# A change to a kernel

A Trainium2 kernel in raw Bass. Each change is traced through the code before it is run; then its result is given, and at the end why.

## The inputs

From the reference program:

~~~python
kernel_name = 'mk_xattn_ffn_d1_seqx_r4_c0eb26'
~~~

The reference program's inputs, by name, type and shape:

~~~text
x: float32 [8, 112, 512]
ctx_1024: float32 [8, 375, 256]
L0_xattn_Wq: float32 [512, 2048]
L0_xattn_Wk: float32 [256, 2048]
L0_xattn_Wv: float32 [256, 2048]
L0_xattn_Wo: float32 [2048, 512]
L0_xattn_gq: float32 [128]
L0_xattn_gk: float32 [128]
L0_ffn_W1: float32 [2048, 512]
L0_ffn_B1: float32 [2048]
L0_ffn_W2: float32 [512, 2048]
L0_ffn_B2: float32 [512]
~~~

## The kernel

This version passes the check below. Parts that the changes do not touch are left out, as marked.

~~~python
from contextlib import ExitStack
import concourse.bass as bass
from concourse import mybir
from concourse.alu_op_type import AluOpType as ALU
ACT = mybir.ActivationFunctionType
AX = mybir.AxisListType
F32 = mybir.dt.float32
F32R = mybir.dt.float32r
BF16 = mybir.dt.bfloat16
P = 128
B, SQ, SKV = 8, 112, 375
D, CD, H, DH, F = 512, 256, 16, 128, 2048
TOK = B * SQ
NT = TOK // P
G = 2
NG = H // G
NB = 4
NI = NG * B // NB
HT = NB * SQ
KT, CT = D // P, CD // P
KC = 3
KP = SKV // KC
WCH = 2 * D * F // (P * 1024)
SK = SKV + 1
PEELED = (NG - 1, NG)
GROUPS = (range(0, 4), range(4, NT))
EPS = 1e-5
QMAX = 127.0
MAGIC = 1.5 * 2.0 ** 23
LN_EXP_TABLES = 6
PRODUCTS = ((0, 0), (0, 1), (1, 0))
def wait(eng, sem, value):
    if isinstance(value, int) and value <= 0:
        return
    eng.wait_ge(sem, value)
def settle(eng, sem):
    eng.sem_inc(sem, 1)
def steps(it):
    return [(it, b) for b in range(1, NB)] + [(it + 1, 0)]
def run(eng, step, peeled=()):
    step(0, 0)
    constant = sorted({0, NI - 1, *peeled})
    for at, following in zip(constant, constant[1:] + [NI]):
        for it, b in steps(at):
            step(it, b)
        if following > at + 1:
            with eng.Fori(at + 1, following) as i:
                for it, b in steps(i):
                    step(it, b)
    step(NI, 1)
    step(NI, 2)
def lives(it, b, lag):
    return not isinstance(it, int) or 0 <= it * NB + b - lag < NI * NB
def first_of(it, value):
    return isinstance(it, int) and it == value
def region(nc, ctx, name, words):
    base = (nc.sbuf_base + 31) // 32 * 32
    ctx.enter_context(nc.sbuf_tensor(name, [P, words], F32))
    def place(part, word, shape, dt):
        return nc.alloc_sbuf_tensor_at(part, shape, dt, offset=base + 4 * word)
    return place
class Chain:
    def __init__(self, eng, sem):
        self.eng, self.sem, self.n = eng, sem, 0
    def __call__(self, ins):
        self.n += 1
        ins.then_inc(self.sem, 1)
        self.eng.wait_ge(self.sem, self.n)
def attention(nc, ctx, x, ctx_t, ctx_r, wq, wk, wv, wo, gq, gk, w12, shared):
    Y = shared.Y
    def sb(name, shape, dt=F32):
        return ctx.enter_context(nc.sbuf_tensor(name, shape, dt))
    def halves(name, shape):
        return [sb(name + part, shape, F32R) for part in ("_hi", "_lo")]
    def sem(name):
        return ctx.enter_context(nc.semaphore(name))
# ... lines 77 to 85 left out
    CTX = halves("CTX", [P, NB, KC, CD])
    WQ = halves("WQ", [P, KT, G * DH])
    WK = halves("WK", [P, CT, G * DH])
    WV = halves("WV", [P, CT, G * DH])
    WO = halves("WO", [P, G, D])
    raw_a = sb("raw_a", [P, 1024])
    raw_b = sb("raw_b", [P, 512])
    raw_ct = sb("raw_ct", [P, CT, SK])
    raw_c = sb("raw_c", [P, KC, CD])
    Q = halves("Q", [P, G, HT])
    q_square = region(nc, ctx, "q_square", G * HT)
    qsq = q_square("qsq", 0, [P, G, HT], F32)
    QSQ = [sb("QSQ_hi", [P, G, HT], F32R), q_square("QSQ_lo", 0, [P, G, HT], F32R)]
    rq = sb("rq", [P, G, NB])
    O = halves("O", [P, G, HT])
    K = [halves(f"K{s}", [P, G, SK]) for s in range(2)]
    ksq = sb("ksq", [P, G, SK])
    KSQ = halves("KSQ", [P, G, SK])
# ... lines 104 to 106 left out
    PT = [halves(f"PT{s}", [P, KC, G * SQ]) for s in range(2)]
    PC = halves("PC", [P, CT, G, HT])
    kps = [ctx.enter_context(nc.psum_tensor(f"kps{h}", [P, 512], F32)) for h in range(G)]
    sps = [ctx.enter_context(nc.psum_tensor(f"sps{h}", [P, 512], F32)) for h in range(G)]
    xps = [ctx.enter_context(nc.psum_tensor(f"xps{h}", [P, 512], F32)) for h in range(2)]
    tps = ctx.enter_context(nc.psum_tensor("tps", [P, 512], F32))
    cps = ctx.enter_context(nc.psum_tensor("cps", [P, 512], F32))
    turned = xps + sps + [tps, cps, kps[0]]
    d_x = [sem(f"d_x{j}") for j in range(NT)]
    d_g, d_a, d_b, d_ct, d_c = (sem(n) for n in ("d_g", "d_a", "d_b", "d_ct", "d_c"))
    s_const, s_eps, s_dve, s_act = sem("s_const"), sem("s_eps"), sem("s_dve"), sem("s_act")
    s_xn, s_xt, s_xh, s_xl = sem("s_xn"), sem("s_xt"), sem("s_xh"), sem("s_xl")
    s_mv, s_stat, s_g = sem("s_mv"), sem("s_stat"), sem("s_g")
    s_wa, s_wb, s_ct, s_c = sem("s_wa"), sem("s_wb"), sem("s_ct"), sem("s_c")
    p_q, p_k, p_n, p_s, p_t, p_c, p_qn, p_o, p_y = (
        sem(n) for n in ("p_q", "p_k", "p_n", "p_s", "p_t", "p_c", "p_qn", "p_o", "p_y"))
# ... lines 123 to 130 left out
    x_rows = x.rearrange("(j p) d -> p j d", p=P)
    wq_v = wq.rearrange("(k p) (g n) -> p k g n", p=P, n=G * DH)
    wk_v = wk.rearrange("(k p) (g n) -> p k g n", p=P, n=G * DH)
    wv_v = wv.rearrange("(k p) (g n) -> p k g n", p=P, n=G * DH)
    wo_v = wo.rearrange("(g h p) n -> p g h n", p=P, h=G)
    ctx_t_v = ctx_t.rearrange("b (k p) s -> b p k s", p=P)
    ctx_r_v = ctx_r.rearrange("b (c p) d -> b p c d", p=KP)
    block = ctx.enter_context(nc.Block())
    @block.sync
    def _(sp):
        def rows(js):
            for j in js:
                sp.dma_start(Y[:, j * D:(j + 1) * D], x_rows[:, j, :]).then_inc(d_x[j], 16)
        a4 = raw_a[:, :].rearrange("p (k n) -> p k n", k=KT)
        a2 = raw_a[:, :].rearrange("p (h n) -> p h n", h=G)
        b2 = raw_b[:, :].rearrange("p (k n) -> p k n", k=CT)
        def context_t(n):
            wait(sp, s_ct, 2 * n)
            sp.dma_start(raw_ct[:, :, :], ctx_t_v[n]).then_inc(d_ct, 16)
        def context(n):
            wait(sp, s_c, 2 * n)
            sp.dma_start(raw_c[0:KP, :, :], ctx_r_v[n]).then_inc(d_c, 16)
        def weights(it, b):
            before, after = (it + (NG - 1)) % NG, (it + 1) % NG
            if b == 0:
                wait(sp, s_wb, 4 * it)
                sp.dma_start(b2, wv_v[:, :, before, :]).then_inc(d_b, 16)
            if b == 1:
                wait(sp, s_wa, 4 * it)
                sp.dma_start(a2, wo_v[:, before, :, :]).then_inc(d_a, 16)
            if b == 2:
                wait(sp, s_wa, 4 * it + 2)
                sp.dma_start(a4, wq_v[:, :, after, :]).then_inc(d_a, 16)
                wait(sp, v_wm, it + 1)
                if first_of(it, NI - 1):
                    wait(sp, p_q, G * NI)
                    for c in range(WCH // 2):
                        sp.dma_start(shared.W1[:, c * 1024:(c + 1) * 1024], w12[c]).then_inc(shared.d_w1, 16)
                else:
                    sp.dma_start(wst[:, :], w12[it + 1]).then_inc(d_wm, 16)
            if b == 3:
                wait(sp, s_wb, 4 * it + 2)
                sp.dma_start(b2, wk_v[:, :, after, :]).then_inc(d_b, 16)
                if first_of(it, NI - 1):
                    wait(sp, p_k, G * NB * NI)
                    sp.dma_start(shared.X[:, :, :], x_rows).then_inc(shared.d_x, 16)
        def step(it, b):
            for half in range(2):
                if first_of(it, half * NG):
                    context(half * NB + b)
            if first_of(it, 0) and b + 1 < NB:
                context_t(b + 1)
            if first_of(it, NG - 1) or first_of(it, NG) and b == 0:
                context_t(NB + (b - 1) % NB)
            if first_of(it, 0) and b == 1:
                sp.dma_start(wst[:, :], w12[0]).then_inc(d_wm, 16)
            if not (first_of(it, 0) and b < 2 or first_of(it, NI) and b > 1):
                weights(it, b)
        rows(GROUPS[0])
        sp.dma_start(a4, wq_v[:, :, 0, :]).then_inc(d_a, 16)
        rows(GROUPS[1])
        sp.dma_start(b2, wk_v[:, :, 0, :]).then_inc(d_b, 16)
        context_t(0)
        sp.dma_start(g[:, 0:1], gq.rearrange("(p a) -> p a", a=1)).then_inc(d_g, 16)
        sp.dma_start(g[:, 1:2], gk.rearrange("(p a) -> p a", a=1)).then_inc(d_g, 16)
        run(sp, step, PEELED)
    @block.gpsimd
    def _(pool):
# ... lines 199 to 202 left out
        pool.affine_select(out=ident[:, :], in_=ident[:, :], compare_op=ALU.not_equal, fill=1.0, base=0,
                           pattern=[[-1, P]], channel_multiplier=1).then_inc(s_const, 1)
        def split(raw, hi, lo, sem_, done):
            settle(pool, n_pool)
            pool.tensor_scalar(hi, raw, 1.0, 0.0, ALU.mult, ALU.add).then_inc(sem_, 1)
            wait(pool, sem_, done + 1)
            pool.tensor_tensor(lo, raw, hi.bitcast(F32), ALU.subtract).then_inc(sem_, 1)
        def flat(t):
            return t[:, :, :].rearrange("p a b -> p (a b)")
        def split_ctx(half, b):
            n = half * NB + b
            wait(pool, d_c, 16 * (n + 1))
            if half:
                wait(pool, p_c, NB * (NG - 1) + b + 1)
            split(raw_c[0:KP].rearrange("p a b -> p (a b)"), CTX[0][0:KP, b].rearrange("p a b -> p (a b)"),
                  CTX[1][0:KP, b].rearrange("p a b -> p (a b)"), s_c, 2 * n)
        def q_squares(it):
            for h in range(G):
                wait(pool, a_qs, G * it + h + 1)
                split(qsq[:, h, :], QSQ[0][:, h, :], QSQ[1][:, h, :], g_qs, 4 * it + 2 * h)
        def k_squares(it, b):
            t = it * NB + b
            for h in range(G):
                wait(pool, a_sq, G * t + h + 1)
                wait(pool, p_n, G * t + (h + 1 - G))
                split(ksq[:, h, :], KSQ[0][:, h, :], KSQ[1][:, h, :], g_ks, 4 * t + 2 * h)
        def split_wv(it):
            wait(pool, d_b, 16 * (2 * it + 1))
            split(raw_b[:, :], flat(WV[0]), flat(WV[1]), s_wb, 4 * it)
        def split_wo(it):
            wait(pool, d_a, 16 * (2 * it + 1))
            split(raw_a[:, :], flat(WO[0]), flat(WO[1]), s_wa, 4 * it)
        def split_wq(it):
            wait(pool, d_a, 16 * (2 * it + 2))
            split(raw_a[:, :], flat(WQ[0]), flat(WQ[1]), s_wa, 4 * it + 2)
        def split_wk(it):
            wait(pool, d_b, 16 * (2 * it + 2))
            wait(pool, p_k, G * NB * it + G * NB)
            split(raw_b[:, :], flat(WK[0]), flat(WK[1]), s_wb, 4 * it + 2)
        def step(it, b):
            if lives(it, b, 0):
                if b == 0:
                    q_squares(it)
                k_squares(it, b)
                for half in range(2):
                    if first_of(it, half * NG):
                        split_ctx(half, b)
            if b == 0 and not first_of(it, 0):
                if first_of(it, NI):
                    wait(pool, p_o, G * (NI - 1))
                split_wv(it)
            if b == 1 and not first_of(it, 0):
                if first_of(it, NI):
                    wait(pool, p_y, 4 * (NI - 1))
                split_wo(it)
            if b == 2 and lives(it, b, 0):
                split_wq(it)
            if b == 3:
                split_wk(it)
                if first_of(it, NI - 1):
                    for n in range(2):
                        pool.wait_ge(v_wred, n + 1)
                        pool.partition_all_reduce(shared.wall[:, n:n + 1], wred[:, n:n + 1], P,
                                                  bass.bass_isa.ReduceOp.max).then_inc(shared.s_wall, 1)
        pool.wait_ge(d_a, 16)
        split(raw_a[:, :], flat(WQ[0]), flat(WQ[1]), s_wa, 0)
        pool.wait_ge(d_b, 16)
        split(raw_b[:, :], flat(WK[0]), flat(WK[1]), s_wb, 0)
        run(pool, step, PEELED)
    @block.tensor
    def _(pe):
        def transposes_of_x():
            pe.wait_ge(s_const, 3)
            for j in range(NT):
                pe.wait_ge(s_xn, j + 1)
                for k in range(KT):
                    ins = pe.transpose(turned[j][:, k * P:(k + 1) * P],
                                       Y[:, j * D + k * P:j * D + (k + 1) * P], ident[:, :])
                ins.then_inc(s_xt, 1)
        def q_projection(it):
            if first_of(it, 0):
                pe.wait_ge(s_xl, len(GROUPS[0]))
                pe.wait_ge(s_wa, 2)
            else:
                pe.wait_ge(s_wa, 4 * it)
                pe.wait_ge(a_lnq, it)
                wait(pe, v_olo, G * (it - 1))
# ... lines 290 to 298 left out
        def k_projection(it, b):
            t = it * NB + b
            if b == 0:
                if first_of(it, 0):
                    pe.wait_ge(s_xl, NT)
                pe.wait_ge(s_wb, 2 if isinstance(it, int) and it == 0 else 4 * it)
            pe.wait_ge(s_ct, 2 * NB * (it // NG) + 2 * b + 2)
            for h in range(G):
# ... lines 307 to 314 left out
        def scores(it, t, b, h):
            s = b % 2
            if b == 0 and h == 0:
                pe.wait_ge(v_qlo, G * it + G)
            pe.wait_ge(v_klo, G * t + h + 1)
            wait(pe, v_max, G * t + (h + 1 - G))
            for n, (st, mo) in enumerate(PRODUCTS):
                ins = pe.matmul(sps[h][0:SQ, 0:SK], Q[st][:, h, b * SQ:(b + 1) * SQ], K[s][mo][:, h, :],
                                start=(n == 0), stop=(n == 2))
            ins.then_inc(p_s, 1)
        def k_norm(t, h):
            pe.wait_ge(v_klo, G * t + h + 1)
            pe.wait_ge(g_ks, 4 * t + 2 * h + 2)
            for mo in range(2):
                ins = pe.matmul(kps[h][0:SQ, 0:SK], ones[:, 0:SQ], KSQ[mo][:, h, :], start=(mo == 0), stop=(mo == 1))
            ins.then_inc(p_n, 1)
        def prob_transposes(t, b, h):
            s = b % 2
            pe.wait_ge(v_pn, G * t + h + 1)
            wait(pe, v_ptlo, G * t + h)
            for c in range(KC):
                ins = pe.transpose(tps[0:KP, c * SQ:(c + 1) * SQ], prob[s][0:SQ, h, c * KP:(c + 1) * KP],
                                   ident[0:SQ, 0:SQ])
            ins.then_inc(p_t, 1)
# ... lines 339 to 349 left out
                                    start=(n == 0), stop=(n == 3 * KC - 1))
                    n += 1
            if cc == CT - 1:
                ins.then_inc(p_c, 1)
        def q_norms(it):
            pe.wait_ge(v_qlo, G * it + G)
            pe.wait_ge(g_qs, 4 * it + 4)
            for h in range(G):
                for b in range(NB):
                    col = 2 * (h * NB + b)
                    for st in range(2):
                        ins = pe.matmul(xps[1][0:SQ, col:col + 2], QSQ[st][:, h, b * SQ:(b + 1) * SQ], ones[:, 0:2],
                                        start=(st == 0), stop=(st == 1))
            ins.then_inc(p_qn, 1)
        def v_projection(i):
            pe.wait_ge(s_wb, 4 * i + 6)
            pe.wait_ge(v_pclo, NB * i + NB)
            pe.wait_ge(a_lnq, min(i + 2, NI) if isinstance(i, int) else i + 2)
            pe.wait_ge(v_y, 4 * i + 1)
            for h in range(G):
                n = 0
                for k in range(CT):
                    for st, mo in PRODUCTS:
                        ins = pe.matmul(xps[h][:, 0:HT], WV[st][:, k, h * DH:(h + 1) * DH], PC[mo][:, k, h, :],
                                        start=(n == 0), stop=(n == 3 * CT - 1))
                        n += 1
                ins.then_inc(p_o, 1)
        def o_projection(i):
            pe.wait_ge(s_wa, 4 * i + 6)
            pe.wait_ge(v_olo, G * i + G)
            third = min(i + 3, NI) if isinstance(i, int) else i + 3
            pe.wait_ge(v_qlo, G * third)
            for oc in range(D // P):
                if oc == 1:
                    pe.wait_ge(a_lnq, third)
                if oc >= 2:
                    pe.wait_ge(v_y, 4 * i + oc)
                n = 0
                for h in range(G):
                    for st, mo in PRODUCTS:
                        ins = pe.matmul(xps[oc % 2][:, 0:HT], WO[st][:, h, oc * P:(oc + 1) * P], O[mo][:, h, :],
                                        start=(n == 0), stop=(n == 3 * G - 1))
                        n += 1
                ins.then_inc(p_y, 1)
        def step(it, b):
            t = it * NB + b
            new, two, three = lives(it, b, 0), lives(it, b, 2), lives(it, b, 3)
            if lives(it, b, 1):
                for h in range(G):
                    scores(it if b else it - 1, t - 1, (b - 1) % NB, h)
                    k_norm(t - 1, h)
            if two:
                prob_transposes(t - 2, (b - 2) % NB, 0)
            if b == 0 and new:
                q_projection(it)
            if b == 3 and not first_of(it, 0):
                v_projection(it - 1)
            if new:
                k_projection(it, b)
            if two:
                prob_transposes(t - 2, (b - 2) % NB, 1)
            if three:
                prob_ctx(it if b == 3 else it - 1, t - 3, (b - 3) % NB, 0)
            if three:
                prob_ctx(it if b == 3 else it - 1, t - 3, (b - 3) % NB, 1)
            if b == 0 and new:
                q_norms(it)
            if b == 0 and not (first_of(it, 0) or first_of(it, 1)):
                o_projection(it - 2)
        transposes_of_x()
# ... lines 420 to 423 left out
    def _(act):
# ... lines 425 to 428 left out
        for n, js in enumerate(GROUPS):
            js = slice(js[0], js[-1] + 1)
            act.wait_ge(s_mv, n + 1)
            act.activation(rstd[:, 0, js], mv[:, js, 1], ACT.Ln, bias=eps[:, :]).then_inc(s_act, 1)
            act.wait_ge(s_act, 2 * n + 1)
            act.activation(rstd[:, 1, js], rstd[:, 0, js], ACT.Exp, scale=-0.5).then_inc(s_act, 1)
        for j in range(NT):
            act.wait_ge(s_xt, j + 1)
            act.activation(XT[0][:, :, j * P:(j + 1) * P], turned[j][:, :].rearrange("p (k n) -> p k n", k=KT),
                           ACT.Copy).then_inc(s_xh, 1)
        act.wait_ge(s_g, 1)
        def q_evacuate(it):
            for h in range(G):
                act.wait_ge(p_q, G * it + h + 1)
                act.activation(qsq[:, h, :], xps[h][:, 0:HT], ACT.Square).then_inc(a_qs, 1)
                act.activation(Q[0][:, h, :], xps[h][:, 0:HT], ACT.Copy, scale=g[:, 2:3]).then_inc(a_qhi, 1)
        def q_norm(it):
            act.wait_ge(p_qn, it + 1)
            wait(act, a_exp, G * NB * it)
            sums = xps[1][0:SQ, 0:2 * G * NB].rearrange("p (h b n) -> p h b n", h=G, n=2)[:, :, :, 0]
            act.activation(rq[0:SQ, :, :], sums, ACT.Ln, bias=eps[0:SQ, :], scale=1.0 / DH).then_inc(a_lnq, 1)
            act.wait_ge(a_lnq, it + 1)
            act.activation(rq[0:SQ, :, :], rq[0:SQ, :, :], ACT.Exp, scale=-0.5).then_inc(a_rq, 1)
        def k_evacuate(it, b):
            t, s = it * NB + b, b % 2
            for h in range(G):
                act.wait_ge(p_k, G * t + h + 1)
                wait(act, g_ks, 4 * t + (2 * h + 2 - 4))
                act.activation(ksq[:, h, :], kps[h][:, 0:SK], ACT.Square).then_inc(a_sq, 1)
                if isinstance(it, int) and t < 2:
                    pass
                else:
                    act.wait_ge(p_s, G * t + (h + 1 - 2 * G))
                act.activation(K[s][0][:, h, :], kps[h][:, 0:SK], ACT.Copy).then_inc(a_khi, 1)
        def k_norm_ln(t, h):
            act.wait_ge(p_n, G * t + h + 1)
            wait(act, v_max, G * t + (h + 1 - G))
            act.activation(kr[0:SQ, h, :], kps[h][0:SQ, 0:SK], ACT.Ln, bias=eps[0:SQ, :], scale=1.0 / DH)\
               .then_inc(a_ln, 1)
        def k_norm_exp(t, h):
            act.wait_ge(a_ln, G * t + h + 1)
            act.activation(kr[0:SQ, h, :], kr[0:SQ, h, :], ACT.Exp, scale=-0.5).then_inc(a_rk, 1)
        def exponentials(t, b):
            s = b % 2
            act.wait_ge(v_nb, t + 1)
            for h in range(G):
                act.activation(prob[s][0:SQ, h, 0:SKV], prob[s][0:SQ, h, 0:SKV], ACT.Exp, scale=rq[0:SQ, h, b:b + 1],
                               bias=small[s][0:SQ, 1, h:h + 1], accum_out=small[s][0:SQ, 2, h:h + 1])\
                   .then_inc(a_exp, 1)
        def prob_high(t, b, h):
            s = b % 2
            act.wait_ge(p_t, G * t + h + 1)
            if not (isinstance(t, int) and t < 2):
                act.wait_ge(p_c, t - 1)
            act.activation(PT[s][0][0:KP, :, h * SQ:(h + 1) * SQ],
                           tps[0:KP, 0:KC * SQ].rearrange("p (c n) -> p c n", c=KC), ACT.Copy).then_inc(a_pthi, 1)
        def prob_ctx_high(t, b):
            act.wait_ge(p_c, t + 1)
            act.activation(PC[0][:, :, :, b * SQ:(b + 1) * SQ],
                           cps[:, 0:CT * G * SQ].rearrange("p (c h n) -> p c h n", c=CT, h=G), ACT.Copy)\
               .then_inc(a_pchi, 1)
        def o_high(i):
            for h in range(G):
                act.wait_ge(p_o, G * i + h + 1)
                act.activation(O[0][:, h, :], xps[h][:, 0:HT], ACT.Copy).then_inc(a_ohi, 1)
        def step(it, b):
            t = it * NB + b
            new, one, two = lives(it, b, 0), lives(it, b, 1), lives(it, b, 2)
            if one:
                k_norm_ln(t - 1, 0)
                k_norm_ln(t - 1, 1)
                k_norm_exp(t - 1, 0)
            if two:
                prob_high(t - 2, (b - 2) % NB, 0)
            if one:
                k_norm_exp(t - 1, 1)
            if b == 0 and new:
                q_evacuate(it)
            if b == 3 and not first_of(it, 0):
                o_high(it - 1)
            if new:
                k_evacuate(it, b)
            if one:
                exponentials(t - 1, (b - 1) % NB)
            if two:
                prob_high(t - 2, (b - 2) % NB, 1)
            if lives(it, b, 3):
                prob_ctx_high(t - 3, (b - 3) % NB)
            if b == 0 and new:
                q_norm(it)
            if first_of(it, NI) and b == 1:
                act.wait_ge(shared.s_wsc, 1)
                act.wait_ge(shared.d_w1, 16 * (WCH // 2))
                round_weights(act, shared, shared.W1[:, 0:2048], 0)
        run(act, step)
        o_high(NI - 1)
        for c in range(1, 4):
            round_weights(act, shared, shared.W1[:, c * 2048:(c + 1) * 2048], 0)
    @block.vector
    def _(dve):
        link = Chain(dve, s_dve)
        def row_stats(js):
            for j in js:
                dve.wait_ge(d_x[j], 16)
                dve.bn_stats(stats[:, j, :], Y[:, j * D:(j + 1) * D]).then_inc(s_stat, 1)
            for j in js:
                dve.wait_ge(s_stat, j + 1)
                ins = dve.bn_aggr(mv[:, j, :], stats[:, j, :])
            ins.then_inc(s_mv, 1)
        def row_norms(js):
            r = slice(js[0], js[-1] + 1)
            newton(dve, link, rstd[:, :, r], mv[:, r, 1])
            for j in js:
                dve.tensor_scalar(Y[:, j * D:(j + 1) * D], Y[:, j * D:(j + 1) * D], mv[:, j, 0:1],
                                  rstd[:, 1, j:j + 1], ALU.subtract, ALU.mult).then_inc(s_xn, 1)
        def x_low(js):
            for j in js:
                dve.wait_ge(s_xh, j + 1)
                dve.tensor_tensor(XT[1][:, :, j * P:(j + 1) * P], turned[j][:, :].rearrange("p (k n) -> p k n", k=KT),
                                  XT[0][:, :, j * P:(j + 1) * P].bitcast(F32), ALU.subtract).then_inc(s_xl, 1)
        def split_ctx_t(n):
            dve.wait_ge(d_ct, 16 * (n + 1))
            if n >= NB:
                dve.wait_ge(p_k, G * (NB * (NG - 1) + n - NB + 1))
            hi, lo = (CTXT[s][:, n % NB].rearrange("p a b -> p (a b)") for s in range(2))
            raw = raw_ct[:, :, :].rearrange("p a b -> p (a b)")
            dve.tensor_scalar(hi, raw, 1.0, 0.0, ALU.mult, ALU.add).then_inc(s_ct, 1)
            dve.wait_ge(s_ct, 2 * n + 1)
            dve.tensor_tensor(lo, raw, hi.bitcast(F32), ALU.subtract).then_inc(s_ct, 1)
        row_stats(GROUPS[0])
        row_stats(GROUPS[1])
# ... lines 560 to 567 left out
        link(dve.tensor_tensor(g[:, 3:4], g[:, 0:1], g[:, 1:2], ALU.mult))
        dve.tensor_scalar(g[:, 2:3], g[:, 3:4], float(DH) ** -0.5, None, ALU.mult).then_inc(s_g, 1)
        def weight_factors():
            wsc = shared.wsc
            dve.wait_ge(shared.s_wall, 2)
            dve.tensor_scalar(wsc[:, 2:4], shared.wall[:, :], 1.0 / (QMAX * QMAX), None, ALU.mult)
            link(dve.reciprocal(wsc[:, 0:2], shared.wall[:, :]))
            dve.tensor_scalar(wsc[:, 0:2], wsc[:, 0:2], QMAX, None, ALU.mult).then_inc(shared.s_wsc, 1)
        def chunk_max(c):
            dve.wait_ge(d_wm, 16 * c + 16)
            settle(dve, n_dve)
            dve.tensor_reduce(wmax[:, bass.ds(c, 1)], wst[:, :], AX.X, ALU.max, apply_absolute_value=True)\
               .then_inc(v_wm, 1)
        def q_low(it, h):
            dve.wait_ge(a_qhi, G * it + h + 1)
            dve.scalar_tensor_tensor(out=Q[1][:, h, :], in0=xps[h][:, 0:HT], scalar=g[:, 2:3],
                                     in1=Q[0][:, h, :].bitcast(F32), op0=ALU.mult, op1=ALU.subtract)\
               .then_inc(v_qlo, 1)
        def k_low(t, b):
            s = b % 2
            for h in range(G):
                dve.wait_ge(a_khi, G * t + h + 1)
                dve.tensor_tensor(K[s][1][:, h, :], kps[h][:, 0:SK], K[s][0][:, h, :].bitcast(F32), ALU.subtract)\
                   .then_inc(v_klo, 1)
# ... lines 592 to 607 left out
        def normalise(t, b):
            s = b % 2
            dve.wait_ge(a_exp, G * t + G)
            dve.reciprocal(small[s][0:SQ, 3, :], small[s][0:SQ, 2, :]).then_inc(v_rs, 1)
            dve.wait_ge(v_rs, t + 1)
            for h in range(G):
                dve.tensor_scalar(prob[s][0:SQ, h, 0:SKV], prob[s][0:SQ, h, 0:SKV], small[s][0:SQ, 3, h:h + 1],
                                  None, ALU.mult).then_inc(v_pn, 1)
        def prob_low(t, b, h):
            s = b % 2
            dve.wait_ge(a_pthi, G * t + h + 1)
            dve.tensor_tensor(PT[s][1][0:KP, :, h * SQ:(h + 1) * SQ],
                              tps[0:KP, 0:KC * SQ].rearrange("p (c n) -> p c n", c=KC),
                              PT[s][0][0:KP, :, h * SQ:(h + 1) * SQ].bitcast(F32), ALU.subtract).then_inc(v_ptlo, 1)
        def prob_ctx_low(t, b):
            dve.wait_ge(a_pchi, t + 1)
            dve.tensor_tensor(PC[1][:, :, :, b * SQ:(b + 1) * SQ],
                              cps[:, 0:CT * G * SQ].rearrange("p (c h n) -> p c h n", c=CT, h=G),
                              PC[0][:, :, :, b * SQ:(b + 1) * SQ].bitcast(F32), ALU.subtract).then_inc(v_pclo, 1)
        def o_low(i):
            for h in range(G):
                dve.wait_ge(a_ohi, G * i + h + 1)
                dve.tensor_tensor(O[1][:, h, :], xps[h][:, 0:HT], O[0][:, h, :].bitcast(F32), ALU.subtract)\
                   .then_inc(v_olo, 1)
        def y_add(i, oc):
            dve.wait_ge(p_y, 4 * i + oc + 1)
            dve.wait_ge(v_y, 4 * i + oc + 1)
            out = Y[:, bass.ds(oc * TOK + (i // NG) * HT, HT)]
            dve.tensor_tensor(out, out, xps[oc % 2][:, 0:HT], ALU.add).then_inc(v_y, 1)
        def step(it, b):
            t = it * NB + b
            new, one, two = lives(it, b, 0), lives(it, b, 1), lives(it, b, 2)
            if two:
                prob_low(t - 2, (b - 2) % NB, 0)
            if one:
                score_max(it if b else it - 1, t - 1, (b - 1) % NB)
            if b == 3 and not first_of(it, 0):
                o_low(it - 1)
            if b == 0 and new:
                for h in range(G):
                    q_low(it, h)
            if new:
                k_low(t, b)
            if one:
                normalise(t - 1, (b - 1) % NB)
            if two:
                prob_low(t - 2, (b - 2) % NB, 1)
            if lives(it, b, 3):
                prob_ctx_low(t - 3, (b - 3) % NB)
            if b == 1 and new:
                chunk_max(it)
            if first_of(it, 0) and b + 1 < NB:
                split_ctx_t(b + 1)
            if first_of(it, NG - 1) or first_of(it, NG) and b == 0:
                split_ctx_t(NB + (b - 1) % NB)
            if first_of(it, 0) and b == 1:
                dve.wait_ge(s_xt, NT)
                dve.memset(Y[:, :], 0.0).then_inc(v_y, 1)
            if first_of(it, NI - 1) and b == 2:
                dve.wait_ge(v_wm, WCH)
                for n in range(2):
                    dve.tensor_reduce(wred[:, n:n + 1], wmax[:, n * WCH // 2:(n + 1) * WCH // 2], AX.X, ALU.max)\
                       .then_inc(v_wred, 1)
            if first_of(it, NI) and b == 0:
                weight_factors()
            if b == 0:
                summed = not (first_of(it, 0) or first_of(it, 1))
                for oc in range(D // P):
                    if summed:
                        y_add(it - 2, oc)
        run(dve, step, PEELED)
        o_low(NI - 1)
        finish_w1(dve, shared, 0)
        for oc in range(D // P):
            y_add(NI - 1, oc)
def newton(dve, link, r, var):
    link(dve.tensor_scalar(r[:, 3, :], var, EPS, -0.5, ALU.add, ALU.mult))
    link(dve.tensor_tensor(r[:, 2, :], r[:, 1, :], r[:, 1, :], ALU.mult))
    link(dve.tensor_tensor(r[:, 2, :], r[:, 2, :], r[:, 3, :], ALU.mult))
    link(dve.tensor_scalar(r[:, 2, :], r[:, 2, :], 1.5, None, ALU.add))
    link(dve.tensor_tensor(r[:, 1, :], r[:, 1, :], r[:, 2, :], ALU.mult))
def round_weights(act, shared, w, n):
    act.activation(w, w, ACT.Copy, bias=MAGIC, scale=shared.wsc[:, n:n + 1]).then_inc(shared.s_round, 1)
def finish_w1(eng, shared, c):
    eng.wait_ge(shared.s_round, c + 1)
    w = shared.W1[:, c * 2048:(c + 1) * 2048]
    if eng.engine == mybir.EngineType.Activation:
        ins = eng.activation(shared.W1q[c][:, :], w, ACT.Copy, bias=-MAGIC)
    else:
        ins = eng.tensor_scalar(shared.W1q[c][:, :], w, MAGIC, None, ALU.subtract)
    ins.then_inc(shared.s_wq1, 1)
def ffn(nc, ctx, w12, b1, b2, out, shared):
    Y, X, wsc = shared.Y, shared.X, shared.wsc
    def sb(name, shape, dt=F32):
        return ctx.enter_context(nc.sbuf_tensor(name, shape, dt))
    def sem(name):
        return ctx.enter_context(nc.semaphore(name))
    FIRST, SECOND = GROUPS
    FT = F // P
    NC = F // 512
    ident, eps = shared.ident, shared.eps
    identb = sb("f_identb", [P, P], BF16)
    W1q, W2 = shared.W1q, sb("W2", [P, FT * D])
    W2q = sb("W2q", [P, FT, D], BF16)
    B1 = sb("B1", [P, F])
    B2 = sb("B2", [P, D])
# ... lines 714 to 725 left out
    acc = ctx.enter_context(nc.psum_tensor("acc", [P, NC, 512], F32))
    tp = [ctx.enter_context(nc.psum_tensor(f"tp{s}", [P, 512], F32)) for s in range(3)]
    yps = ctx.enter_context(nc.psum_tensor("yps", [P, 512], F32))
    turned = tp + [acc[:, 0, :], yps, acc[:, 2, :], acc[:, 3, :]]
    d_w2, d_b, d_out = [sem(f"d_w2{c}") for c in range(4)], sem("d_bias"), sem("d_out")
    s_id, s_dve, s_stats, s_factor, s_xn2, s_xr, s_wq2, s_y2 = (
        sem(n) for n in ("f_id", "f_dve", "s_stats", "s_factor", "s_xn2", "s_xr", "s_wq2", "s_y2"))
# ... lines 733 to 737 left out
    block = ctx.enter_context(nc.Block())
    def finish_w2(eng, c):
        eng.wait_ge(shared.s_round, 4 + c + 1)
        eng.tensor_scalar(W2q[:, 4 * c:4 * c + 4, :].rearrange("p a b -> p (a b)"), W2[:, c * 2048:(c + 1) * 2048],
                          MAGIC, 0.0, ALU.subtract, ALU.add).then_inc(s_wq2, 1)
    @block.sync
    def _(sp):
        for c in range(4):
            for n in (2 * c, 2 * c + 1):
                sp.dma_start(W2[:, n * 1024:(n + 1) * 1024], w12[WCH // 2 + n]).then_inc(d_w2[c], 16)
        sp.dma_start(B1[:, :], b1.rearrange("(a f) -> a f", a=1).to_broadcast([P, F])).then_inc(d_b, 16)
        sp.dma_start(B2[:, :], b2.rearrange("(a f) -> a f", a=1).to_broadcast([P, D])).then_inc(d_b, 16)
        for j in range(NT):
            sp.wait_ge(s_fin, j + 1)
            sp.dma_start(out_rows[:, j, :], X[:, j, :]).then_inc(d_out, 16)
        sp.wait_ge(d_out, 16 * NT)
    @block.gpsimd
    def _(pool):
        pool.tensor_copy(identb[:, :], ident[:, :]).then_inc(s_id, 1)
        finish_w2(pool, 0)
        finish_w2(pool, 1)
    @block.tensor
    def _(pe):
        for j in range(NT):
            for oc in range(D // P):
                ins = pe.transpose(turned[j][:, oc * P:(oc + 1) * P],
                                   Y[:, oc * TOK + j * P:oc * TOK + (j + 1) * P], ident[:, :])
            ins.then_inc(s_yt, 1)
        pe.wait_ge(s_x1, len(FIRST))
        pe.wait_ge(s_id, 1)
        def turn_x(js):
            for j in js:
                pe.wait_ge(s_xq, j + 1)
                wait(pe, s_xqc, j - 2)
                tb = tp[j % 3][:, :].bitcast(BF16)
                for k in range(KT):
                    ins = pe.transpose(tb[:, k * P:(k + 1) * P], xq[:, j, k * P:(k + 1) * P], identb[:, :])
                ins.then_inc(s_xqt, 1)
        def up(j):
            pe.wait_ge(s_xqc, j + 1)
            for c in range(NC):
                wait(pe, s_h, NC * (j - 1) + c + 1)
                if j == 0 and c == 2:
                    pe.wait_ge(s_x1, NT)
                for k in range(KT):
                    ins = pe.matmul(acc[:, c, :], xqT[:, k, j * P:(j + 1) * P], W1q[k][:, c * 512:(c + 1) * 512],
                                    start=(k == 0), stop=(k == KT - 1))
                ins.then_inc(s_acc, 1)
        def turn(j):
            if j == 0:
                pe.wait_ge(s_xqc, NT)
            pe.wait_ge(s_hq, j + 1)
            for q in range(4):
                n = 4 * j + q
                wait(pe, s_htc, n - 2)
                tb = tp[n % 3][:, :].bitcast(BF16)
                for k in range(4):
                    f = 4 * q + k
                    ins = pe.transpose(tb[:, k * P:(k + 1) * P], hq[:, f * P:(f + 1) * P], identb[:, :])
                ins.then_inc(s_ht, 1)
        def down(j):
            pe.wait_ge(s_htc, 4 * j + 4)
            wait(pe, s_y2, j)
            if j == 0:
                pe.wait_ge(s_wq2, 4)
            for f in range(FT):
                ins = pe.matmul(yps[:, :], hqT[j % 2][:, f, :], W2q[:, f, :], start=(f == 0), stop=(f == FT - 1))
            ins.then_inc(s_o, 1)
        turn_x(FIRST)
        pe.wait_ge(shared.s_wq1, 4)
        up(0)
        for j in range(NT + 1):
            if j + 1 < NT:
                up(j + 1)
            if j == 0:
                turn_x(SECOND)
            if j > 0:
                down(j - 1)
            if j < NT:
                turn(j)
    @block.scalar
    def _(act):
        def row_rstd(n, js):
            r = slice(js[0], js[-1] + 1)
            act.wait_ge(s_mv, n + 1)
            act.activation(rstd[:, 0, r], mv[:, r, 1], ACT.Ln, bias=eps[:, :]).then_inc(s_act, 1)
            act.wait_ge(s_act, 2 * n + 1)
            act.activation(rstd[:, 1, r], rstd[:, 0, r], ACT.Exp, scale=-0.5).then_inc(s_act, 1)
        def row_magic(n, js):
            act.wait_ge(s_factor, n + 1)
            for j in js:
                act.activation(xn[:, j, :], xn[:, j, :], ACT.Copy, bias=MAGIC, scale=amax[:, 1, j:j + 1])\
                   .then_inc(s_xr, 1)
        def x_columns(js):
            for j in js:
                act.wait_ge(s_xqt, j + 1)
                act.activation(xqT[:, :, j * P:(j + 1) * P],
                               tp[j % 3][:, :].bitcast(BF16)[:, 0:512].rearrange("p (a b) -> p a b", a=KT),
                               ACT.Copy).then_inc(s_xqc, 1)
        def round_w2(c):
            act.wait_ge(d_w2[c], 32)
            round_weights(act, shared, W2[:, c * 2048:(c + 1) * 2048], 1)
        def gelu(j):
            act.wait_ge(s_h, NC * (j + 1))
            act.activation(h[j % 2][:, :], h[j % 2][:, :], ACT.Gelu_apprx_tanh).then_inc(s_gelu, 1)
        def hidden_magic(j):
            act.wait_ge(s_hs, j + 1)
            act.activation(h[j % 2][:, :], h[j % 2][:, :], ACT.Copy, bias=MAGIC, scale=hmax[:, 1, j:j + 1])\
               .then_inc(s_hr, 1)
        def hidden_columns(j):
            for q in range(4):
                act.wait_ge(s_ht, 4 * j + q + 1)
                if q == 0:
                    wait(act, s_o, j - 1)
                act.activation(hqT[j % 2][:, 4 * q:4 * q + 4, :],
                               tp[(4 * j + q) % 3][:, :].bitcast(BF16)[:, 0:512].rearrange("p (a b) -> p a b", a=4),
                               ACT.Copy).then_inc(s_htc, 1)
        for c in range(1, 4):
            finish_w1(act, shared, c)
        row_rstd(0, FIRST)
        round_w2(0)
        round_w2(1)
        row_magic(0, FIRST)
        x_columns(FIRST)
        row_rstd(1, SECOND)
        round_w2(2)
        gelu(0)
        row_magic(1, SECOND)
        hidden_magic(0)
        x_columns(SECOND)
        for j in range(NT):
            if j + 1 < NT:
                gelu(j + 1)
            hidden_columns(j)
            if j == 0:
                round_w2(3)
            if j + 1 < NT:
                hidden_magic(j + 1)
    @block.vector
    def _(dve):
        link = Chain(dve, s_dve)
        def add_attention(j):
            dve.wait_ge(s_yt, j + 1)
            dve.tensor_tensor(X[:, j, :], X[:, j, :], turned[j][:, :], ALU.add).then_inc(s_x1, 1)
        def row_stats(j):
            dve.wait_ge(s_x1, j + 1)
            dve.bn_stats(stats[:, j, :], X[:, j, :]).then_inc(s_stats, 1)
        def row_norms(js):
            r = slice(js[0], js[-1] + 1)
            newton(dve, link, rstd[:, :, r], mv[:, r, 1])
            for j in js:
                dve.tensor_scalar(xn[:, j, :], X[:, j, :], mv[:, j, 0:1], rstd[:, 1, j:j + 1],
                                  ALU.subtract, ALU.mult).then_inc(s_xn2, 1)
        def row_factors(js):
            r = slice(js[0], js[-1] + 1)
            for j in js:
                dve.wait_ge(s_xn2, j + 1)
                ins = dve.tensor_reduce(amax[:, 0, j:j + 1], xn[:, j, :], AX.X, ALU.max, apply_absolute_value=True)
            link(ins)
            dve.tensor_scalar(amax[:, 2, r], amax[:, 0, r], wsc[:, 2:3], None, ALU.mult)
            link(dve.reciprocal(amax[:, 1, r], amax[:, 0, r]))
            dve.tensor_scalar(amax[:, 1, r], amax[:, 1, r], QMAX, None, ALU.mult).then_inc(s_factor, 1)
        def quantise(js):
            for j in js:
                dve.wait_ge(s_xr, j + 1)
                dve.tensor_scalar(xq[:, j, :], xn[:, j, :], MAGIC, None, ALU.subtract).then_inc(s_xq, 1)
        def group_stats(js):
            for j in js:
                row_stats(j)
            for j in js:
                dve.wait_ge(s_stats, j + 1)
                ins = dve.bn_aggr(mv[:, j, :], stats[:, j, :])
            ins.then_inc(s_mv, 1)
        def dequantise(j):
            for c in range(NC):
                dve.wait_ge(s_acc, NC * j + c + 1)
                if j >= 2 and c == 0:
                    dve.wait_ge(s_hq, j - 1)
                dve.scalar_tensor_tensor(out=h[j % 2][:, c * 512:(c + 1) * 512], in0=acc[:, c, :],
                                         scalar=amax[:, 2, j:j + 1], in1=B1[:, c * 512:(c + 1) * 512],
                                         op0=ALU.mult, op1=ALU.add).then_inc(s_h, 1)
        def hidden_scale(j):
            dve.wait_ge(s_gelu, j + 1)
            link(dve.tensor_reduce(hmax[:, 0, j:j + 1], h[j % 2][:, :], AX.X, ALU.max, apply_absolute_value=True))
            link(dve.tensor_scalar(hmax[:, 2, j:j + 1], hmax[:, 0, j:j + 1], wsc[:, 3:4], None, ALU.mult))
            link(dve.reciprocal(hmax[:, 3, j:j + 1], hmax[:, 0, j:j + 1]))
            dve.tensor_scalar(hmax[:, 1, j:j + 1], hmax[:, 3, j:j + 1], QMAX, None, ALU.mult).then_inc(s_hs, 1)
        def hidden_round(j):
            dve.wait_ge(s_hr, j + 1)
            wait(dve, s_ht, 4 * j)
            dve.tensor_scalar(hq[:, :], h[j % 2][:, :], MAGIC, None, ALU.subtract).then_inc(s_hq, 1)
        def scale_output(j):
            dve.wait_ge(s_o, j + 1)
            wait(dve, s_fin, j)
            dve.scalar_tensor_tensor(out=y2[:, :], in0=yps[:, :], scalar=hmax[:, 2, j:j + 1], in1=B2[:, :],
                                     op0=ALU.mult, op1=ALU.add).then_inc(s_y2, 1)
        def finish(j):
            dve.wait_ge(s_y2, j + 1)
            dve.tensor_tensor(X[:, j, :], X[:, j, :], y2[:, :], ALU.add).then_inc(s_fin, 1)
        dve.wait_ge(shared.d_x, 16)
        for n, js in enumerate((FIRST, SECOND)):
            for j in js:
                add_attention(j)
            group_stats(js)
            if n == 1:
                dve.wait_ge(d_b, 32)
                dequantise(0)
            dve.wait_ge(s_act, 2 * n + 2)
# ... lines 946 to 967 left out
class Shared:
    def __init__(self, nc, ctx):
        def sb(name, shape, dt=F32):
            return ctx.enter_context(nc.sbuf_tensor(name, shape, dt))
        self.Y = sb("Y", [P, KT * TOK])
        xt, ct = KT * TOK, NB * CT * SK
        early, late = region(nc, ctx, "early", 2 * xt + 1024), region(nc, ctx, "late", 2 * ct)
        self.XT = [early(f"XT{n}", xt * n, [P, KT, TOK], F32R) for n in range(2)]
        self.wst = early("wst", 2 * xt, [P, 1024], F32)
        self.W1 = early("W1", 0, [P, KT * F], F32)
        self.CTXT = [late(f"CTXT{n}", ct * n, [P, NB, CT, SK], F32R) for n in range(2)]
        self.X = late("X", 0, [P, NT, D], F32)
        self.W1q = [late("W1q0", NT * D, [P, F], BF16), late("W1q1", NT * D + F // 2, [P, F], BF16),
                    early("W1q2", 0, [P, F], BF16), early("W1q3", F // 2, [P, F], BF16)]
        self.ident, self.eps = sb("ident", [P, P]), sb("eps", [P, 1])
        self.wall = sb("wall", [P, 2])
        self.wsc = sb("wsc", [P, 4])
        self.d_w1, self.d_x, self.s_wall, self.s_wsc, self.s_round, self.s_wq1 = (
            ctx.enter_context(nc.semaphore(n)) for n in ("d_w1", "d_x_again", "s_wall", "s_wsc", "s_round", "s_wq1"))
def build(nc, x, ctx_t, ctx_r, wq, wk, wv, wo, gq, gk, w12, b1, b2, out):
    with ExitStack() as both:
        shared = Shared(nc, both)
        with ExitStack() as ctx:
            attention(nc, ctx, x, ctx_t, ctx_r, wq, wk, wv, wo, gq, gk, w12, shared)
        with ExitStack() as ctx:
            ffn(nc, ctx, w12, b1, b2, out, shared)
def kernel(**inputs):
    import numpy as np
    import concourse.bacc as bacc
    from concourse.bass_utils import run_bass_kernel_spmd
    x = np.ascontiguousarray(inputs["x"]).reshape(TOK, D)
    c = np.ascontiguousarray(inputs["ctx_1024"])
    ctx_t = np.zeros((B, CD, SK), c.dtype)
    ctx_t[:, :, :SKV] = c.transpose(0, 2, 1)
    w1t = np.asarray(inputs["L0_ffn_W1"]).T.reshape(KT, P, 2, 1024).transpose(0, 2, 1, 3).reshape(-1, P, 1024)
    w2t = np.asarray(inputs["L0_ffn_W2"]).T.reshape(-1, 2, P, D).transpose(0, 2, 1, 3).reshape(-1, P, 1024)
    arrays = {
        "x": x, "ctx_t": ctx_t, "ctx_r": c,
        "wq": inputs["L0_xattn_Wq"], "wk": inputs["L0_xattn_Wk"], "wv": inputs["L0_xattn_Wv"],
        "wo": inputs["L0_xattn_Wo"], "gq": inputs["L0_xattn_gq"], "gk": inputs["L0_xattn_gk"],
        "w12": np.concatenate([w1t, w2t]), "b1": inputs["L0_ffn_B1"], "b2": inputs["L0_ffn_B2"],
    }
    arrays = {"in_" + k: np.ascontiguousarray(v) for k, v in arrays.items()}
    nc = bacc.Bacc("TRN2", target_bir_lowering=False, num_devices=1)
    args = [nc.dram_tensor(k, v.shape, mybir.dt.from_np(v.dtype), kind="ExternalInput").ap()
            for k, v in arrays.items()]
    args.append(nc.dram_tensor("out_0", (TOK, D), F32, kind="ExternalOutput").ap())
# ... lines 1015 to 1018 left out
~~~

## The check

Each version is built for the chip and then run in the instruction-level simulator with its race detector on. The run must end, and the outputs must be finite and agree with the reference within bounds. A version can fail by a data race, a semaphore race, a deadlock, NaN or inf, wrong values, a read of memory that it has not written, or a refusal by the build. The simulator fills memory that was never written with NaN and refuses most reads of bytes that still belong to an earlier tile.

## Change 1, to the kernel above

~~~diff
--- before.py
+++ after.py
@@ -152,26 +152,30 @@
             sp.dma_start(raw_c[0:KP, :, :], ctx_r_v[n]).then_inc(d_c, 16)
         def weights(it, b):
             before, after = (it + (NG - 1)) % NG, (it + 1) % NG
+            last = first_of(it, NI - 1)
+            skipped = 2 * first_of(it, NI)
             if b == 0:
-                wait(sp, s_wb, 4 * it)
+                wait(sp, s_wb, 4 * it - skipped)
                 sp.dma_start(b2, wv_v[:, :, before, :]).then_inc(d_b, 16)
             if b == 1:
-                wait(sp, s_wa, 4 * it)
+                wait(sp, s_wa, 4 * it - skipped)
                 sp.dma_start(a2, wo_v[:, before, :, :]).then_inc(d_a, 16)
             if b == 2:
-                wait(sp, s_wa, 4 * it + 2)
-                sp.dma_start(a4, wq_v[:, :, after, :]).then_inc(d_a, 16)
+                if not last:
+                    wait(sp, s_wa, 4 * it + 2)
+                    sp.dma_start(a4, wq_v[:, :, after, :]).then_inc(d_a, 16)
                 wait(sp, v_wm, it + 1)
-                if first_of(it, NI - 1):
+                if last:
                     wait(sp, p_q, G * NI)
                     for c in range(WCH // 2):
                         sp.dma_start(shared.W1[:, c * 1024:(c + 1) * 1024], w12[c]).then_inc(shared.d_w1, 16)
                 else:
                     sp.dma_start(wst[:, :], w12[it + 1]).then_inc(d_wm, 16)
             if b == 3:
-                wait(sp, s_wb, 4 * it + 2)
-                sp.dma_start(b2, wk_v[:, :, after, :]).then_inc(d_b, 16)
-                if first_of(it, NI - 1):
+                if not last:
+                    wait(sp, s_wb, 4 * it + 2)
+                    sp.dma_start(b2, wk_v[:, :, after, :]).then_inc(d_b, 16)
+                else:
                     wait(sp, p_k, G * NB * NI)
                     sp.dma_start(shared.X[:, :, :], x_rows).then_inc(shared.d_x, 16)
         def step(it, b):
@@ -227,11 +231,13 @@
                 wait(pool, p_n, G * t + (h + 1 - G))
                 split(ksq[:, h, :], KSQ[0][:, h, :], KSQ[1][:, h, :], g_ks, 4 * t + 2 * h)
         def split_wv(it):
-            wait(pool, d_b, 16 * (2 * it + 1))
-            split(raw_b[:, :], flat(WV[0]), flat(WV[1]), s_wb, 4 * it)
+            skipped = first_of(it, NI)
+            wait(pool, d_b, 16 * (2 * it + 1 - skipped))
+            split(raw_b[:, :], flat(WV[0]), flat(WV[1]), s_wb, 4 * it - 2 * skipped)
         def split_wo(it):
-            wait(pool, d_a, 16 * (2 * it + 1))
-            split(raw_a[:, :], flat(WO[0]), flat(WO[1]), s_wa, 4 * it)
+            skipped = first_of(it, NI)
+            wait(pool, d_a, 16 * (2 * it + 1 - skipped))
+            split(raw_a[:, :], flat(WO[0]), flat(WO[1]), s_wa, 4 * it - 2 * skipped)
         def split_wq(it):
             wait(pool, d_a, 16 * (2 * it + 2))
             split(raw_a[:, :], flat(WQ[0]), flat(WQ[1]), s_wa, 4 * it + 2)
@@ -255,10 +261,11 @@
                 if first_of(it, NI):
                     wait(pool, p_y, 4 * (NI - 1))
                 split_wo(it)
-            if b == 2 and lives(it, b, 0):
+            if b == 2 and lives(it, b, 0) and not first_of(it, NI - 1):
                 split_wq(it)
             if b == 3:
-                split_wk(it)
+                if not first_of(it, NI - 1):
+                    split_wk(it)
                 if first_of(it, NI - 1):
                     for n in range(2):
                         pool.wait_ge(v_wred, n + 1)
@@ -362,7 +369,7 @@
                                         start=(st == 0), stop=(st == 1))
             ins.then_inc(p_qn, 1)
         def v_projection(i):
-            pe.wait_ge(s_wb, 4 * i + 6)
+            pe.wait_ge(s_wb, 4 * i + 6 - 2 * first_of(i, NI - 1))
             pe.wait_ge(v_pclo, NB * i + NB)
             pe.wait_ge(a_lnq, min(i + 2, NI) if isinstance(i, int) else i + 2)
             pe.wait_ge(v_y, 4 * i + 1)
@@ -375,7 +382,7 @@
                         n += 1
                 ins.then_inc(p_o, 1)
         def o_projection(i):
-            pe.wait_ge(s_wa, 4 * i + 6)
+            pe.wait_ge(s_wa, 4 * i + 6 - 2 * first_of(i, NI - 1))
             pe.wait_ge(v_olo, G * i + G)
             third = min(i + 3, NI) if isinstance(i, int) else i + 3
             pe.wait_ge(v_qlo, G * third)
@@ -516,14 +523,14 @@
                 prob_ctx_high(t - 3, (b - 3) % NB)
             if b == 0 and new:
                 q_norm(it)
-            if first_of(it, NI) and b == 1:
-                act.wait_ge(shared.s_wsc, 1)
-                act.wait_ge(shared.d_w1, 16 * (WCH // 2))
-                round_weights(act, shared, shared.W1[:, 0:2048], 0)
+            if first_of(it, NI):
+                if b == 0:
+                    act.wait_ge(shared.s_wsc, 1)
+                    act.wait_ge(shared.d_w1, 16 * (WCH // 2))
+                for c in ((0, 1), (2,), (3,))[b]:
+                    round_weights(act, shared, shared.W1[:, c * 2048:(c + 1) * 2048], 0)
         run(act, step)
         o_high(NI - 1)
-        for c in range(1, 4):
-            round_weights(act, shared, shared.W1[:, c * 2048:(c + 1) * 2048], 0)
     @block.vector
     def _(dve):
         link = Chain(dve, s_dve)
@@ -675,9 +682,12 @@
                 for oc in range(D // P):
                     if summed:
                         y_add(it - 2, oc)
+            if first_of(it, NI) and b > 0:
+                for c in ((), (0, 1), (2,))[b]:
+                    finish_w1(dve, shared, c)
         run(dve, step, PEELED)
         o_low(NI - 1)
-        finish_w1(dve, shared, 0)
+        finish_w1(dve, shared, 3)
         for oc in range(D // P):
             y_add(NI - 1, oc)
 def newton(dve, link, r, var):
@@ -688,14 +698,11 @@
     link(dve.tensor_tensor(r[:, 1, :], r[:, 1, :], r[:, 2, :], ALU.mult))
 def round_weights(act, shared, w, n):
     act.activation(w, w, ACT.Copy, bias=MAGIC, scale=shared.wsc[:, n:n + 1]).then_inc(shared.s_round, 1)
-def finish_w1(eng, shared, c):
-    eng.wait_ge(shared.s_round, c + 1)
-    w = shared.W1[:, c * 2048:(c + 1) * 2048]
-    if eng.engine == mybir.EngineType.Activation:
-        ins = eng.activation(shared.W1q[c][:, :], w, ACT.Copy, bias=-MAGIC)
-    else:
-        ins = eng.tensor_scalar(shared.W1q[c][:, :], w, MAGIC, None, ALU.subtract)
-    ins.then_inc(shared.s_wq1, 1)
+def finish_w1(dve, shared, c):
+    dve.wait_ge(shared.s_round, c + 1)
+    wait(dve, shared.s_wq1, c)
+    dve.tensor_scalar(shared.W1q[c][:, :], shared.W1[:, c * 2048:(c + 1) * 2048], MAGIC, None, ALU.subtract)\
+       .then_inc(shared.s_wq1, 1)
 def ffn(nc, ctx, w12, b1, b2, out, shared):
     Y, X, wsc = shared.Y, shared.X, shared.wsc
     def sb(name, shape, dt=F32):
@@ -804,7 +811,6 @@
                 ins = pe.matmul(yps[:, :], hqT[j % 2][:, f, :], W2q[:, f, :], start=(f == 0), stop=(f == FT - 1))
             ins.then_inc(s_o, 1)
         turn_x(FIRST)
-        pe.wait_ge(shared.s_wq1, 4)
         up(0)
         for j in range(NT + 1):
             if j + 1 < NT:
@@ -852,8 +858,6 @@
                 act.activation(hqT[j % 2][:, 4 * q:4 * q + 4, :],
                                tp[(4 * j + q) % 3][:, :].bitcast(BF16)[:, 0:512].rearrange("p (a b) -> p a b", a=4),
                                ACT.Copy).then_inc(s_htc, 1)
-        for c in range(1, 4):
-            finish_w1(act, shared, c)
         row_rstd(0, FIRST)
         round_w2(0)
         round_w2(1)
~~~

### Trace

1. The hunks in order.
 - SP `weights`: at it=NI the `s_wb`/`s_wa` waits drop by 2. At it=NI-1 the WQ and WK loads (raw_a, raw_b, `d_a`, `d_b`) and their waits go.
 - Pool: `split_wv`/`split_wo` counts drop at NI; `split_wq`/`split_wk` are skipped at NI-1.
 - PE: `v_projection` and `o_projection` waits drop by 2 at i=NI-1.
 - ACT: W1 rounding moves into steps (NI,0..2).
 - DVE: `finish_w1` for chunks 0,1 at (NI,1), 2 at (NI,2), 3 after the run.
 - `finish_w1` becomes DVE only, with a new wait on `s_wq1`.
 - FFN: PE loses `pe.wait_ge(shared.s_wq1, 4)`; ACT loses its three `finish_w1` calls.

2. Constants: NG=8, NB=4, NI=16, G=2, WCH=16. `run` always makes 0 and 15 constant, and `steps(15)` yields (15,1),(15,2),(15,3),(16,0) as Python ints; (16,1),(16,2) follow. Inside Fori, `first_of` gives False, so the subtracted term is 0 and the symbolic trips keep their old values. (15,0) may be symbolic, but no special case is wanted there.

3. `s_wb` on Pool. The first WK split gives 2. it=0, b=3: 4. it=1: WV 6, WK 8. In general WV ends at 4it+2, WK at 4it+4. it=15: WV 60 to 62, WK skipped. it=16: base 4*16-2=62, the inner wait is 63, the end is 64. `v_projection(14)` waits 62, which is split_wv(15). `v_projection(15)` waits 60+6-2=64. `k_projection(15,0)` waits 60, reached at it=14. Every count agrees.

4. `s_wa`. First WQ 2, then 4 at it=0; WO ends at 4it+2, WQ at 4it+4. it=15: WO 62, WQ skipped. it=16: 62 to 64. `o_projection(14)` waits 62, `o_projection(15)` 64, `q_projection(15)` 60. The calls for i=15 stand in left-out PE lines; the bodies' `isinstance(i, int)` forms fit an int argument.

5. DMA counts. `d_b`: one load at the start, 2 after it=0, 31 after WV at it=15, 32 after WV at 16. Pool waits 16*(33-1)=16*32. `d_a` runs the same way. Could the load at (16,0) overwrite raw_b while a split reads it? SP waits `s_wb` at 64-2=62, the low half of split_wv(15), the last reader. For raw_a at (16,1), 62 is the low half of split_wo(15). Each count is complete before the next DMA on its semaphore is issued.

6. What did the removed waits cover? `split_wk(15)` carried a `p_k` wait that protected WK, which is no longer written. WV at (16,0) is guarded by `wait(pool, p_o, 30)`, the end of v_projection(14). WO at (16,1) is guarded by `p_y` 60, the end of o_projection(14). On SP, the W1 load keeps `v_wm` 16 (wst read) and `p_q` 32 (XT read). The X load keeps `p_k` 128 (CTXT read). Neither target is touched by the splits, so nothing hung on the dropped waits.

7. Is `d_w1` or `s_wsc` late enough for a cycle at ACT (16,0)? ACT waits after all its other work in that step. DVE reaches `weight_factors` after prob_low, score_max, normalise and prob_ctx_low of step (16,0), whose ACT producers precede the wait. `s_wall` needs Pool (15,3), which needs `v_wred` from DVE (15,2). `d_w1` needs SP (15,2), whose waits are met by DVE (15,1) and PE (15,0). No edge comes back to ACT's later work.

8. DVE (16,1) waits `s_round` 2, given at the end of ACT (16,0). Before that wait DVE has issued prob_low(63,0) and (63,1). ACT (16,1) needs `p_t` 127 and 128; PE's second transpose needs `v_ptlo` 127, from the start of DVE (16,1). ACT then rounds chunk 2 (`s_round` 3), which DVE waits for at (16,2) after prob_ctx_low(63). That needs `a_pchi` 64, from ACT (16,2), which rests on `p_c` 64 and so on `v_ptlo` 128, already issued. Chunk 3 rounds at ACT (16,2), giving 4. ACT then runs o_high(15), and DVE runs o_low(15) before finishing chunk 3. The chain advances. The left-out prob_ctx waits are not guessed at.

9. `y_add(14)` at DVE (16,0) waits on o_projection(14), which needs `v_olo` 30, `v_qlo` 32 and `a_lnq` 16, all from earlier steps. ACT's new block does not stand before any of them.

10. Aliases in `early`, in words: XT 0..7167, wst 7168..8191, W1 0..8191; W1q2 0..1023 and W1q3 1024..2047, both in W1 chunk 0. Can finishing chunk 2 overwrite chunk 0 before it is read? `wait(dve, shared.s_wq1, c)` requires 2, so chunks 0 and 1 are finished. Chunk 3 requires 3. ACT's rounding of chunk 0 is behind `s_round` 1. Chunks 2 and 3 read words 4096..8191, clear of both outputs.

11. Aliases in `late`, 6016 words: X 0..3583, W1q0 3584..4607, W1q1 4608..5631, over CTXT1 (3008..6015). This write now comes at (16,1), earlier than before. The last CTXT reader is k_projection(15,3). DVE's k_low(63) at (15,3) waits `a_khi` 128; ACT issued that after `p_k` 128. So both writes follow the last read. The X DMA occupies disjoint words.

12. Operands: DVE reads fp32 SBUF and writes bf16 SBUF with a subtract of MAGIC, the form previously used for chunk 0. Subtracting MAGIC equals the old ACT bias of -MAGIC. W1 is rounded with the same scale column, four `s_round` increments come first, and W2 still counts from 5.

13. Is W1q complete when PE runs `up(0)` without the `s_wq1` wait? All four writes are DVE instructions of the first block. The PE also waits `s_x1` and `s_xqc`, which follow from second-block DVE work. DVE is a strict FIFO by the Trainium skill's TensorE page. Completion of finish_w1(3) also comes across the block end. The same boundary must already carry the final `y_add` to PE's first transposes of Y, which wait for nothing in the second block. That printed dependence shows that the block end joins engines and their completed work, so W1q is covered too.

14. Weighing: the shifted counts match at 62 and 64, no cycle appears, and the values are unchanged. The riskiest access is W1q2/W1q3 written over W1 chunk 0, closed by `wait(dve, shared.s_wq1, c)`; next is PE's read of W1q after the removed wait, closed by the block boundary. A pass is forecast, with residual doubt over the left-out PE lines.

Verdict before the run: it passes the check (chance of passing: 92 in 100).

### Result

The version passed the check.

## Why change 1 passed

A near version failed with a data race:

~~~text
RaceCondition: Single-core race (core 0)
WRITE(W1q2_58) without proper synchronization with prior op READ(W1_52) which is DVE instruction #1032, but this WRITE is only synchronized with DVE instructions through #1031.
Prior Instruction I-3970 : DVE TensorScalarPtr wait:S[s_round]>=1 out=[dt.bfloat16@W1q0_56_set:[[2048, 128], [1, 2048]]] in=[dt.float32@W1_52_set:[[8192, 128], [1, 2048]], 12582912] op0=AluOpType.subtract reverse0=False op1=AluOpType.bypass reverse1=False apply_transpose=False is_tensor_scalar_addr=False is_scalar_tensor_tensor=False is_tensor_tensor_scan=False negate_second_output=False 
[cut]
~~~

From that version to this one:

~~~diff
--- before.py
+++ after.py
@@ -701,5 +701,7 @@
 def finish_w1(dve, shared, c):
     dve.wait_ge(shared.s_round, c + 1)
-    dve.tensor_scalar(shared.W1q[c][:, :], shared.W1[:, c * 2048:(c + 1) * 2048], MAGIC, None, ALU.subtract)
+    wait(dve, shared.s_wq1, c)
+    dve.tensor_scalar(shared.W1q[c][:, :], shared.W1[:, c * 2048:(c + 1) * 2048], MAGIC, None, ALU.subtract)\
+       .then_inc(shared.s_wq1, 1)
 def ffn(nc, ctx, w12, b1, b2, out, shared):
     Y, X, wsc = shared.Y, shared.X, shared.wsc
@@ -985,6 +987,6 @@
         self.wall = sb("wall", [P, 2])
         self.wsc = sb("wsc", [P, 4])
-        self.d_w1, self.d_x, self.s_wall, self.s_wsc, self.s_round = (
-            ctx.enter_context(nc.semaphore(n)) for n in ("d_w1", "d_x_again", "s_wall", "s_wsc", "s_round"))
+        self.d_w1, self.d_x, self.s_wall, self.s_wsc, self.s_round, self.s_wq1 = (
+            ctx.enter_context(nc.semaphore(n)) for n in ("d_w1", "d_x_again", "s_wall", "s_wsc", "s_round", "s_wq1"))
 def build(nc, x, ctx_t, ctx_r, wq, wk, wv, wo, gq, gk, w12, b1, b2, out):
     with ExitStack() as both:
~~~

The weakest place is memory sharing. `W1q2` (words 0 to 1023 of `early`) and `W1q3` (1024 to 2047) lie over chunk 0 of `W1`. Chunk 0 is read by the `finish_w1` call that writes `W1q0`. Change 1 puts all four calls on DVE, so only a completion wait or an explicit drain orders the later write behind the earlier read. `wait(dve, shared.s_wq1, c)` with `.then_inc(shared.s_wq1, 1)` gives it: 2 before `W1q2`, 3 before `W1q3`.

The near version lacks both. Its message names exactly this pair: WRITE `W1q2_58` against READ `W1_52` by DVE instruction #1032, I-3970, whose output is `W1q0_56_set`; the write was synchronized only through #1031. The deciding rule, from the message, is that queue order on DVE does not count as ordering a write after a read. The Trainium skill's VectorE page measures stale same-engine reads after writes, not this write-after-read case; chip behaviour of the near version is not run.

In the kernel before the change, chunk 0 was finished on DVE in the attention block and chunks 1 to 3 on ACT in the FFN block, so the block boundary separated the pair. The removed `pe.wait_ge(shared.s_wq1, 4)` is safe because all four writes now precede that boundary. The skipped reloads match their counts: both split semaphores end at 64.

The trace in hindsight. The forecast was right. Step 10 decided it: it placed `W1q2` and `W1q3` over chunk 0 and closed the overlap with `wait(dve, shared.s_wq1, c)`, the pair in the near version's message. Recounting 62 and 64 on the split semaphores, 32 loads each, `p_o` 30, `p_y` 60 and the word ranges agrees. Step 13 inferred the joining block end from the unguarded transposes of `Y`; the pass supports that in the simulator only. Steps 3 and 4 leaned on the unprinted PE calls for i=15 and step 8 left `prob_ctx` open; the pass shows no deadlock there.

To carry over. When work split between engines or blocks is gathered onto one queue, lay out the words of aliased buffers and check that a wait or an explicit drain puts each write over an earlier instruction's input behind that instruction's completion.
